# A change to a kernel

A Trainium2 kernel in Tile. Each change is traced through the code before it is run; then its result is given, and at the end why.

## The kernel

This version passes the check below. Parts that the changes do not touch are left out, as marked.

~~~python
from contextlib import ExitStack
import concourse.bass as bass
import concourse.tile as tile
from concourse import mybir
from concourse.bass import ds
from concourse.masks import make_identity
FP = mybir.dt.float32
I32 = mybir.dt.int32
AF = mybir.ActivationFunctionType
ALU = mybir.AluOpType
AX = mybir.AxisListType
PSUM = bass.MemoryType.PSUM
SUM_MIN, SUM_MAX = 1e-25, 1e30
def general_path(tc: tile.TileContext, a: dict, out: bass.AP):
    ctx = ExitStack()
    with ctx:
        nc = tc.nc
        x = a["x"]
        B, H, W, C = x.shape
        N = H * W
        P = 128
        NB = N // P
        CH = 1024
        NCH = N // CH
        const = ctx.enter_context(tc.tile_pool(name="const", bufs=1))
        small = ctx.enter_context(tc.tile_pool(name="small", bufs=4))
# ... lines 27 to 30 left out
        p_p = ctx.enter_context(tc.tile_pool(name="p", bufs=9))
        pt_p = ctx.enter_context(tc.tile_pool(name="pt", bufs=3))
        o_p = ctx.enter_context(tc.tile_pool(name="o", bufs=2))
        ps_s = ctx.enter_context(tc.tile_pool(name="ps_s", bufs=2, space=PSUM))
        ps_t = ctx.enter_context(tc.tile_pool(name="ps_t", bufs=2, space=PSUM))
        ps_o = ctx.enter_context(tc.tile_pool(name="ps_o", bufs=2, space=PSUM))
        def s_tile():
            return ps_s.tile([P, CH], FP, tag="s", name="s")
        def t_tile():
            return ps_t.tile([P, 512], FP, tag="t", name="t")
        def o_tile():
            return ps_o.tile([P, 512], FP, tag="o", name="o")
# ... lines 43 to 50 left out
        def ctile(shape, name):
            return const.tile(shape, FP, tag=name, name=name)
        def column(dst, src):
            nc.scalar.dma_start(dst, src.rearrange("(c o) -> c o", o=1))
        def rows(dst, src):
            nc.scalar.dma_start(dst, src.partition_broadcast(dst.shape[0]))
        ident = ctile([P, P], "ident")
        make_identity(nc, ident)
        ones = ctile([C, C], "ones")
# ... lines 60 to 64 left out
        for base, mult in ((0, 1), (C // 8 - 1, -1)):
# ... lines 66 to 70 left out
        def twice(name, src):
            t = ctile([C, 2, C], name)
            for i in range(2):
                nc.scalar.dma_start(t[:, i, :], src)
            return t.rearrange("p i f -> p (i f)")
# ... lines 76 to 80 left out
        wq0, wk0 = twice("wq0", a["L0_conv_Wq"]), twice("wk0", a["L0_conv_Wk"])
        bq0, bk0 = column_twice("bq0", a["L0_conv_bq"]), column_twice("bk0", a["L0_conv_bk"])
        wv0 = ctile([C, C], "wv0")
# ... lines 84 to 90 left out
        gw2, gb2 = ctile([C, C], "gw2"), ctile([C, C], "gb2")
        rows(gw2, a["L2_conv_gn_w"])
        rows(gb2, a["L2_conv_gn_b"])
        bqk2 = ctile([P, 2, C], "bqk2")
        rows(bqk2[:, 0, :], a["L2_conv_bq"])
        rows(bqk2[:, 1, :], a["L2_conv_bk"])
        bv2 = column_twice("bv2", a["L2_conv_bv"])
        bp2 = ctile([C, 1], "bp2")
        column(bp2, a["L2_conv_bp"])
        wq3, wk3 = twice("wq3", a["L3_conv_wq"]), twice("wk3", a["L3_conv_wk"])
        bq3, bk3 = column_twice("bq3", a["L3_conv_bq"]), column_twice("bk3", a["L3_conv_bk"])
        wv3 = ctile([C, C], "wv3")
        nc.scalar.dma_start(wv3, a["L3_conv_wv"])
        bv3 = ctile([P, C], "bv3")
        rows(bv3, a["L3_conv_bv"])
        wp3 = ctile([C + 1, C], "wp3")
        nc.scalar.dma_start(wp3[:C, :], a["L3_conv_wp"])
        nc.scalar.dma_start(wp3[C : C + 1, :], a["L3_conv_bp"].rearrange("(o c) -> o c", o=1))
        g3, b3 = ctile([C, 1], "g3"), ctile([C, 1], "b3")
        column(g3, a["L3_conv_gamma"])
        column(b3, a["L3_conv_beta"])
        wl2 = ctile([C, 4, C], "wl2")
# ... lines 113 to 117 left out
        w2 = ctile([C, 3, C], "w2")
# ... lines 119 to 121 left out
        wqk2 = w2[:, 0:2, :].rearrange("p i f -> p (i f)")
        wv2 = w2[:, 2, :]
        wp2 = ctile([P, C], "wp2")
        nc.vector.tensor_copy(wp2[:C, :], wt[:C, 3, :])
        nc.vector.tensor_copy(wp2[C:, :], wt[:C, 3, :])
        def spectral(n, dsts):
# ... lines 128 to 132 left out
            def col(name):
# ... lines 134 to 161 left out
        D8, D2 = C // 8, C // 2
# ... lines 163 to 171 left out
        def scores(dst, q, blk, k, c, kk, step):
            for i in range(2):
                r = slice(i * step, i * step + kk)
                nc.tensor.matmul(
                    dst[:, ds(i * 512, 512)],
                    q[r, ds(blk * P, P)],
                    k[r, ds(c * CH + i * 512, 512)],
                    start=True, stop=True,
                )
        def project(dst, w, rhs, m, evacuate):
            for c in range(NCH):
                s = s_tile()
                for i in range(2):
                    nc.tensor.matmul(
                        s[:m, ds(i * 512, 512)], w, rhs[:, ds(c * CH + i * 512, 512)],
                        start=True, stop=True,
                    )
                evacuate(c, dst, s)
        def biased(bias):
            def evacuate(c, dst, s):
                if c % 2 == 0:
                    nc.vector.tensor_scalar(dst[:, ds(c * CH, CH)], s, bias, None, ALU.add)
                else:
                    nc.scalar.activation(dst[:, ds(c * CH, CH)], s, AF.Identity, bias=bias)
# ... lines 196 to 204 left out
        def attention(q, k, v, kk, step, nch, d, group, finish):
            units = NB * nch
            st = {}
            nms, os, on = {}, {}, {}
# ... lines 209 to 248 left out
            def combine(blk, o):
# ... lines 250 to 252 left out
                if i == 0:
                    on[g] = o_p.tile([P, group, d], FP, tag=f"on{d}", name="on")
                if nch == 1:
                    total = o[:, 0, :]
                else:
                    least = small.tile([P, 1], FP, tag="least", name="least")
# ... lines 259 to 265 left out
                    total = small.tile([P, d], FP, tag="total", name="total")
                    nc.vector.tensor_reduce(total, ow.rearrange("p c f -> p f c"), AX.X, ALU.add)
                rz = small.tile([P, 1], FP, tag="rz", name="rz")
# ... lines 269 to 282 left out
        def transposed(o, d, name):
# ... lines 284 to 286 left out
            oT = o_p.tile([d, 512], FP, tag=name, name=name)
# ... lines 288 to 293 left out
        def layer0(xin):
            xT = xa("x0")
# ... lines 296 to 305 left out
            acc = [o_tile(), o_tile(), t_tile(), t_tile()]
            LAG = 6
            ps, vs, nms, zs = {}, {}, {}, {}
            for u in range(NB * NCH + LAG):
                if u < NB * NCH:
# ... lines 311 to 320 left out
                    if c == NCH - 1:
                        least = small.tile([P, 1], FP, tag="least", name="least")
# ... lines 323 to 326 left out
                        rz = small.tile([P, 1], FP, tag="rz", name="rz")
# ... lines 328 to 354 left out
        def layer1(x1):
# ... lines 356 to 366 left out
            M = N // 4
# ... lines 368 to 374 left out
            def finish(i, o):
                oT = transposed(o, D2 + 1, "oT1")
                cols = ds(i * 512, 512)
                t = t_tile()
                nc.tensor.matmul(t[:C, :], wo1, oT, start=True, stop=True)
                nc.vector.scalar_tensor_tensor(
                    x2[:, cols], t[:C, :], sigma1, x1[:, cols], ALU.mult, ALU.add
                )
# ... lines 383 to 388 left out
        def layer2(x2):
# ... lines 390 to 414 left out
            xn = xa("xn2").rearrange("p (h c) -> p h c", c=H)
# ... lines 416 to 450 left out
            def finish(g, o):
                for r in range(2):
                    t = t_tile()
                    rr = slice(r * C, (r + 1) * C)
                    nc.tensor.matmul(t[:C, :], wp2[rr, :], o[rr, :, 0:H], start=True, stop=True)
                    nc.vector.scalar_tensor_tensor(
                        x3v[:, r, 8 * g : 8 * g + 8, :], t[:C, :].rearrange("p (t c) -> p t c", c=H), bp2,
                        x2v[:, r, 8 * g : 8 * g + 8, :], ALU.add, ALU.add,
                    )
            attention(q, k, v, H, H, NCH, H + 1, 8, finish)
            return x3
        def layer3(x3, dst):
# ... lines 463 to 484 left out
            def finish(g, o):
                oT = transposed(o, C + 1, "oT3")
                t = t_tile().rearrange("p (i f) -> p i f", f=C)
                for i in range(4):
                    nc.tensor.matmul(t[:, i, :], oT[:, ds(i * P, P)], wp3, start=True, stop=False)
                    nc.tensor.matmul(
                        t[:, i, :], h[:, ds((g * 4 + i) * P, P)], ident[:C, :C], start=False, stop=True
                    )
                y = o_p.tile([P, 4, C], FP, tag="y", name="y")
                nc.vector.tensor_copy(y, t[:, 0:4, :])
                nc.sync.dma_start(dst[:, g * 4 : g * 4 + 4, :], y)
# ... lines 496 to 504 left out
def fast_path(tc: tile.TileContext, a: dict, out: bass.AP, bad):
    nc = tc.nc
    x = a["x"]
    B, H, W, C = x.shape
    N = H * W
    P = 128
    W2 = W // 2
    S = N // 2
    NC = S // 512
    NB = N // P
    D8, D2 = C // 8, C // 2
    MID, END = 0, 1
    ctx = ExitStack()
# ... lines 518 to 529 stand in the diff
    quarter = lambda q: slice(q * 32, q * 32 + 32)
    chunk = lambda c: ds(c * 512, 512)
    wide = lambda j: ds(j * 1024, 1024)
    every = slice(0, P)
    def tokens(ap):
        return ap.rearrange("(k r) (i w) c -> r w k i c", r=4, i=2)
    def load_x(st):
        st["xin"] = t = x_tile("xin").rearrange("p (k i c) -> p k i c", i=2, c=C)
        src = tokens(x[st["b"]])
# ... lines 539 to 541 left out
    def ctile(shape, name):
        return const.tile(shape, FP, tag=name, name=name)
    load = [nc.scalar.dma_start]
    def column(name, src, reps=2):
        t = ctile([P, 1], name)
        n = P // reps
        for i in range(reps):
            load[0](t[i * n : (i + 1) * n, :], src.rearrange("(c o) -> c o", o=1))
        return t
    def rows(dst, src):
        load[0](dst, src.partition_broadcast(dst.shape[0]))
    def diagonal(name, src):
        t = ctile([P, P], name)
        nc.gpsimd.memset(t, 0.0)
        for i in range(2):
            load[0](t[half(i), half(i)], src)
        return t
    def fourfold(name, src):
        t = ctile([P, P], name)
        for i in range(2):
            for j in range(2):
                load[0](t[half(i), half(j)], src)
        return t
    state = [{"b": b} for b in range(B)]
    load_x(state[0])
    ident = ctile([P, P], "ident")
# ... lines 568 to 587 stand in the diff
        n = src.shape[-1]
        t = small.tile([P, W2], FP, tag="newton", name="newton")[:, 0:n]
        nc.gpsimd.tensor_tensor(dst, src, minus_half[:, 0:n], ALU.pow)
        nc.vector.tensor_tensor(t, dst, dst, ALU.mult)
        nc.vector.tensor_tensor(t, t, src, ALU.mult)
        nc.vector.tensor_scalar(t, t, -0.5, 1.5, ALU.mult, ALU.add)
        nc.vector.tensor_tensor(dst, dst, t, ALU.mult)
    now = [0]
    due, before, urgent = {}, {}, []
    back = {"gen": iter(()), "at": None, "credit": 0.0, "tempo": 1.0}
    def background(tempo, *phases):
        def pieces():
            for ph in phases:
                yield from ph
        assert back["at"] is None
        back.update(gen=pieces(), credit=0.0, tempo=tempo)
        back["at"] = next(back["gen"], None)
# ... lines 605 to 615 left out
    def step(first=None):
        back["credit"] = min(back["credit"] + back["tempo"], 2.0)
        for f in before.pop(now[0], ()):
            f()
        if first is not None:
            first()
        work = due.pop(now[0], [])
        for n, f in enumerate(work):
            if n == len(work) // 2:
                advance(MID)
            f()
        if not work:
            advance(MID)
        advance(END)
        now[0] += 1
    def until(st, *names):
        while not all(n in st for n in names):
            yield MID
    def evacuate(on, dst, src, bias=None):
        if on == "DVE":
            if bias is None:
                nc.vector.tensor_copy(dst, src)
            else:
                nc.vector.tensor_scalar(dst, src, bias, None, ALU.add)
        elif bias is None:
            nc.scalar.copy(dst, src)
        else:
            nc.scalar.activation(dst, src, AF.Identity, bias=bias)
    def project_stacked(on, dst, w, rhs, bias=None):
        for j in range(NC // 2):
            yield MID
            s = s_tile()
# ... lines 648 to 663 stand in the diff
            s = s_tile()
            for k in range(8):
                nc.tensor.matmul(s[:, ds(k * P, P)], rhs[:, ds((g * 8 + k) * P, P)], w, start=True, stop=True)
            nc.vector.tensor_tensor(
                v[:, g * 16 : g * 16 + 16, :], s.rearrange("p (k f) -> p k f", f=C),
                bias.unsqueeze(1).to_broadcast([P, 16, C]), ALU.add,
            )
    def before0(on, st):
        xin = st.pop("xin")
        xT = st["x"] = x_tile("xT")
        for g in range(2):
            yield MID
            s = s_tile()
# ... lines 677 to 693 stand in the diff
                zs[m] = small.tile([P, NC], FP, tag="z0", name="z0")
            s = s_tile()
# ... lines 696 to 702 stand in the diff
            nc.scalar.activation(p, s, AF.Exp, accum_out=zs[m][:, c : c + 1])
            if c == NC - 1:
                nc.vector.tensor_reduce(zsum[:, m : m + 1], zs.pop(m), AX.X, ALU.add)
                nc.vector.reciprocal(rz[:, m : m + 1], zsum[:, m : m + 1])
        def scale(t):
            vs = scaled[t] = z_p.tile([P, C], FP, tag="vs", name="vs", bufs=1)
# ... lines 709 to 714 left out
        def add(t, e, n, vs):
            if 0 <= t < pairs:
                m, c = divmod(2 * t + n, NC)
                if m == 0 and e == 0:
                    acc[c] = acc_tile()
                for i in range(2):
                    nc.tensor.matmul(
                        acc[c][half(i), :], vs[half(e), :], ps[2 * t + n][half(e), chunk(i)],
                        start=(m == 0 and e == 0), stop=(m == NB - 1 and e == 1),
                    )
                    yield
        def adds(t, n):
            lower, upper = add(t, 0, n, scaled[t]), add(t - 1, 1, n, scaled[t])
            for row_tile in (lower, upper) * 3:
                next(row_tile, None)
            if n == 1:
                del scaled[t]
                for u in (2 * t - 2, 2 * t - 1):
                    ps.pop(u, None)
        def finish():
# ... lines 735 to 743 stand in the diff
            g = start + t + 3
            before.setdefault(g, []).append(lambda t=t: scale(t))
            due.setdefault(g, []).extend([lambda t=t, n=n: adds(t, n) for n in range(2)])
        due[start + pairs + 3].append(finish)
# ... lines 748 to 754 stand in the diff
        yield from project_stacked(on, th, wth1, x1)
        M = N // 4
        NK = M // P
        rest = x_tile("pg")
        pg, g = rest[:, 0:M], rest[:, M : M + NK * 32].rearrange("p (k f) -> p k f", f=32)
        for c in range(NC):
            yield MID
            s = s_tile()
# ... lines 763 to 779 left out
        ps, accs, zaccs, os = {}, {}, {}, {}
        def scores(j, k):
            ss = [s_tile() for e in range(2)]
            for e in range(2):
                for i in range(2):
                    r = slice((2 * e + i) * 32, (2 * e + i) * 32 + D8)
                    nc.tensor.matmul(ss[e][:, chunk(i)], pg[r, ds(k * P, P)], th[r, chunk(2 * j + e)], start=True, stop=True)
            ps[j, k] = pk = [p_tile() for e in range(2)]
            for e in range(2):
                nc.scalar.activation(pk[e], ss[e], AF.Exp)
# ... lines 790 to 813 stand in the diff
                nc.tensor.matmul(
# ... lines 815 to 856 stand in the diff
            c, j = divmod(u, NB)
            s = s_tile()
# ... lines 859 to 865 stand in the diff
            nc.scalar.activation(p, s, AF.Exp)
            if j == 1:
                zaccs[c] = z_p.tile([P, 1024], FP, tag="zacc", name="zacc")
            if j >= 1:
                nc.vector.tensor_tensor(zaccs[c], ps[u - 1] if j == 1 else zaccs[c], p, ALU.add)
        def then(u):
            c, j = divmod(u, NB)
# ... lines 873 to 875 left out
            for e in range(2):
                for i in range(2):
                    nc.tensor.matmul(
                        accs[c][e][half(i), :], v[half(e), j, :], p[half(e), chunk(i)],
                        start=(j == 0), stop=(j == NB - 1),
                    )
            if j == NB - 1:
                o = os[c] = o_tile("o")
# ... lines 884 to 900 stand in the diff
            due.setdefault(g, []).extend([lambda u=u: then(u) for u in (2 * t, 2 * t + 1)])
        for t in range(pairs):
            step(lambda: (first(2 * t), first(2 * t + 1)))
        return 0
    def before2(on, st):
        x2 = st["x"]
        G = H // 2
        xc, xn = x_tile("xc"), x_tile("xn")
        grouped = lambda ap: ap.rearrange("p (g r) -> p g r", r=S // G)
        small_tile = lambda name: small.tile([P, G], FP, tag=name, name=name)
        halves = [(slice(i * G // 2, (i + 1) * G // 2), wide(i)) for i in range(2)]
        stat, mean = small_tile("stat2"), small_tile("mean2")
        for gs, sl in halves:
            yield MID
            nc.vector.tensor_reduce(stat[:, gs], grouped(x2[:, sl]), AX.X, ALU.add)
        yield MID
        t = s_tile()[:, 0:G]
        nc.tensor.matmul(t, avg2, stat, start=True, stop=True)
# ... lines 919 to 925 stand in the diff
        stat = small_tile("stat2")
        yield MID
        for gs, sl in halves:
            yield MID
            if on == "ACT":
                nc.scalar.activation(xn[:, sl], xc[:, sl], AF.Square)
            else:
                nc.vector.tensor_tensor(xn[:, sl], xc[:, sl], xc[:, sl], ALU.mult)
# ... lines 934 to 942 left out
        nc.vector.tensor_tensor(
            fac, gw2.rearrange("p (g j) -> p g j", j=2), rstd.unsqueeze(2).to_broadcast([P, G, 2]), ALU.mult
        )
        xn = xn.rearrange("p (w h) -> p w h", h=H)
        xcv, fac = xc.rearrange("p (h w) -> p h w", w=W2), fac.rearrange("p g j -> p (g j)")
        for i in range(2):
            hs = slice(i * H // 2, (i + 1) * H // 2)
            yield MID
            nc.vector.tensor_tensor(
# ... lines 952 to 983 stand in the diff
        for g in range(2):
            yield MID
            s = s_tile()
            for i in range(2):
                for e in range(2):
                    nc.tensor.matmul(
# ... lines 990 to 1023 stand in the diff
        col = lambda name: small.tile([P, 1], FP, tag=name, name=name)
        stat = small.tile([P, 2], FP, tag="stat3", name="stat3")
        sums, mean = col("sums3"), col("mean3")
        for i in range(2):
            yield MID
            nc.vector.tensor_reduce(stat[:, i : i + 1], h[:, wide(i)], AX.X, ALU.add)
        yield MID
        nc.vector.tensor_tensor(sums, stat[:, 0:1], stat[:, 1:2], ALU.add)
        t = s_tile()[:, 0:1]
        nc.tensor.matmul(t, avg3, sums, start=True, stop=True)
# ... lines 1034 to 1046 left out
        sums = col("sums3")
        nc.vector.tensor_tensor(sums, stat[:, 0:1], stat[:, 1:2], ALU.add)
        yield MID
        t = s_tile()[:, 0:1]
        nc.tensor.matmul(t, avg3, sums, start=True, stop=True)
        var, fac = col("var3"), col("fac3")
        nc.vector.tensor_scalar(var, t, 1e-3, None, ALU.add)
        inverse_root(fac, var)
        nc.vector.tensor_tensor(fac, fac, g3, ALU.mult)
# ... lines 1056 to 1091 stand in the diff
            out=avg16, in_=avg16, compare_op=ALU.is_ge, fill=0.0, base=base,
            pattern=[[-mult * D8, 16], [0, D8]], channel_multiplier=mult,
        )
    avg3 = ctile([P, 2, 8, D8], "avg3")
    for i in range(2):
        nc.gpsimd.tensor_tensor(avg3[:, i, :, :], avg16[:, 0:8, :], avg16[:, 8:16, :], ALU.add)
    avg3 = avg3.rearrange("p i g j -> p (i g j)")
# ... lines 1099 to 1118 stand in the diff
    w2 = ctile([P, 4, C], "w2")
    wqk2 = w2[:, 0:2, :].rearrange("p i f -> p (i f)")
    wv2, wp2 = w2[:, 2, :], w2[:, 3, :]
    wth1, wpg1 = ctile([P, P], "wth1"), ctile([P, P], "wpg1")
    wo1 = [ctile([P, P], f"wo1_{e}") for e in range(2)]
    for t in (wth1, wpg1, *wo1):
        nc.gpsimd.memset(t, 0.0)
    spectra = (
        ("theta", [(wth1[half(q % 2), q * 32 : q * 32 + D8], half(q % 2), slice(0, D8)) for q in range(4)]),
        ("phi", [(wpg1[:, q * 32 : q * 32 + D8], every, slice(0, D8)) for q in range(4)]),
        ("g", [(wpg1[:, q * 32 + D8 : q * 32 + 2 * D8], every, slice(q * D8, q * D8 + D8)) for q in range(4)]),
        ("o", [(wo1[q // 2][quarter(q), half(q % 2)], quarter(q), slice(0, C)) for q in range(4)]),
    )
    at = 10 * C
    loaded = {}
# ... lines 1134 to 1156 stand in the diff
            inverse_root(dst, t)
            nc.vector.tensor_tensor(dst, dst, t, ALU.mult)
            nc.vector.tensor_scalar(dst, dst, 1e-12, None, ALU.add)
            nc.vector.reciprocal(dst, dst)
        for n, dsts in spectra:
            w, u, s, vb = loaded[n]
            r, d = a["L1_conv_w_" + n].shape
            col = lambda name: small.tile([P, 1], FP, tag=name, name=name)
# ... lines 1165 to 1181 left out
            nc.vector.tensor_reduce(sq, u, AX.X, ALU.add)
            inverse_norm(rn, sq)
            nc.vector.tensor_scalar(u, s, rn, None, ALU.mult)
            nc.vector.tensor_tensor(u, s, u, ALU.mult)
            nc.vector.tensor_reduce(rs, u, AX.X, ALU.add)
            nc.vector.reciprocal(rs, rs)
            if n == "o":
# ... lines 1189 to 1194 stand in the diff
    def alone(*phases):
# ... lines 1196 to 1230 stand in the diff
    free = layer2(s3, free)
    drain()
    background(0.6, before3("ACT", s3))
    free = layer3(s2, free)
    drain()
# ... lines 1236 to 1247 stand in the diff
    nc.tensor.matmul(t[0:1, 0:1], least[:, 0:1], ones[:, 0:1], start=True, stop=True)
    nc.vector.tensor_copy(bad, t[0:1, 0:1])
    ctx.close()
def conv_seq_kernel(tc: tile.TileContext, a: dict, out: bass.AP):
    nc = tc.nc
    with tc.tile_pool(name="flag", bufs=1) as flag:
# ... lines 1254 to 1289 left out
~~~

## The check

Each version is built for the chip and then run in the instruction-level simulator with its race detector on. The run must end, and the outputs must be finite and agree with the reference within bounds. A version can fail by a data race, a semaphore race, a deadlock, NaN or inf, wrong values, a read of memory that it has not written, or a refusal by the build. The simulator fills memory that was never written with NaN and refuses most reads of bytes that still belong to an earlier tile. Tile gives a tile its slot at its first write; tiles of one tag take their slots in the order in which the code first writes them, while other ready work may be reordered; a deadlock over slots is found when the kernel is built.

## Change 1, to the kernel above

~~~diff
--- before.py
+++ after.py
@@ -518,12 +518,11 @@
     ctx.enter_context(tc.manual_schedule())
     pool = lambda name, bufs, **kw: ctx.enter_context(tc.tile_pool(name=name, bufs=bufs, **kw))
     const, small = pool("const", 1), pool("small", 2)
-    x_p, xx_p, p_p, z_p, o_p = pool("x", 10), pool("xx", 3), pool("p", 10), pool("z", 2), pool("o", 2)
+    x_p, p_p, z_p, o_p = pool("x", 13), pool("p", 14), pool("z", 2), pool("o", 2)
     ps_s, ps_a = pool("ps_s", 2, space=PSUM), pool("ps_a", 4, space=PSUM)
     s_tile = lambda: ps_s.tile([P, 1024], FP, tag="s", name="s")
     acc_tile = lambda: ps_a.tile([P, 512], FP, tag="a", name="acc")
     x_tile = lambda name: x_p.tile([P, S], FP, tag="x", name=name)
-    twofold = lambda name: xx_p.tile([P, 2, S], FP, tag="xx", name=name)
     p_tile = lambda: p_p.tile([P, 1024], FP, tag="p", name="p")
     o_tile = lambda name: o_p.tile([P, 512], FP, tag=name, name=name)
     half = lambda i: slice(i * C, (i + 1) * C)
@@ -568,20 +567,46 @@
     make_identity(nc, ident)
     ones = ctile([P, P], "ones")
     nc.gpsimd.memset(ones, 1.0)
-    wq0, wk0, wv0 = fourfold("wq0", a["L0_conv_Wq"]), diagonal("wk0", a["L0_conv_Wk"]), diagonal("wv0", a["L0_conv_Wv"])
-    bq0, bk0 = column("bq0", a["L0_conv_bq"]), column("bk0", a["L0_conv_bk"])
+    def twice(dst, src):
+        for i in range(2):
+            load[0](dst[half(i), :], src)
+    scratch = x_tile("scratch")
+    form = {}
+    def load_form(n, at, wq, wk, bq):
+        w, b = scratch[:, at : at + P].rearrange("p (j f) -> p j f", j=2), scratch[0:C, at + P : at + P + 1]
+        twice(w[:, 0, :], wq)
+        twice(w[:, 1, :], wk)
+        load[0](b, bq.rearrange("(c o) -> c o", o=1))
+        form[n] = w, b, scratch[0:C, at + P + 1 : at + 3 * P + 1].rearrange("p (j f) -> p j f", j=2)
+    def quadratic_form(n, factor):
+        w, b, wT = form[n]
+        t = s_tile()
+        for j in range(2):
+            nc.tensor.transpose(t[0:C, ds(j * P, P)], w[:, j, :], ident)
+        nc.vector.tensor_copy(wT, t[0:C, 0 : 2 * P].rearrange("p (j f) -> p j f", j=2))
+        yield MID
+        t = s_tile()
+        nc.tensor.matmul(t[:, 0:P], wT[:, 0, :], wT[:, 1, :], start=True, stop=True)
+        nc.tensor.matmul(t[:, 512:513], wT[:, 1, :], b, start=True, stop=True)
+        A, col = blocks[n]
+        for i in range(2):
+            nc.vector.tensor_scalar(A[half(i), half(i)], t[half(i), half(i)], factor, None, ALU.mult)
+        nc.vector.tensor_scalar(col, t[:, 512:513], factor, None, ALU.mult)
+    blocks = {n: (ctile([P, P], f"A{n}"), ctile([P, 1], f"Ab{n}")) for n in (0, 3)}
+    load_form(0, 0, a["L0_conv_Wq"], a["L0_conv_Wk"], a["L0_conv_bq"])
+    wv0 = diagonal("wv0", a["L0_conv_Wv"])
     bv0, gamma0 = ctile([P, C], "bv0"), ctile([P, 1], "gamma0")
     rows(bv0, a["L0_conv_bv"])
     rows(gamma0, a["L0_conv_gamma"])
+    for n in (0, 3):
+        nc.gpsimd.memset(blocks[n][0], 0.0)
+    NCHECK = B * (NB + 2 + 2 * NC * 8)
+    all_z, all_r = ctile([P, NCHECK], "all_z"), ctile([P, NCHECK], "all_r")
     checks = [0]
-    MAXCHECK = 64
-    total_z, total_r = ctile([P, MAXCHECK], "total_z"), ctile([P, MAXCHECK], "total_r")
-    nc.gpsimd.memset(total_z, 0.0)
-    nc.gpsimd.memset(total_r, 0.0)
-    def check_columns():
-        n = checks[0]
-        checks[0] += 1
-        return total_z[:, n : n + 1], total_r[:, n : n + 1]
+    def check_columns(n):
+        i = checks[0]
+        checks[0] += n
+        return all_z[:, i : i + n], all_r[:, i : i + n]
     minus_half = ctile([P, W2], "minus_half")
     nc.gpsimd.memset(minus_half, -0.5)
     def inverse_root(dst, src):
@@ -648,16 +673,11 @@
             for i in range(2):
                 nc.tensor.matmul(s[:, chunk(i)], w, rhs[:, chunk(2 * j + i)], start=True, stop=True)
             evacuate(on, dst[:, wide(j)], s, bias)
-    def project_twice(on, dst, w, rhs, bias):
-        for c in range(NC):
-            yield MID
-            s = s_tile()
-            for i in range(2):
-                for d in range(2):
-                    nc.tensor.matmul(
-                        s[half(d), chunk(i)], w[half(i), half(d)], rhs[half(i), chunk(c)], start=True, stop=True
-                    )
-            evacuate(on, dst[:, :, chunk(c)], s.rearrange("p (i f) -> p i f", i=2), bias)
+    def swapped(name, t):
+        o = x_tile(name)
+        for i in range(2):
+            nc.sync.dma_start(o[half(i), :], t[half(1 - i), :])
+        return o
     def values(v, w, rhs, bias):
         for g in range(2):
             yield MID
@@ -677,17 +697,16 @@
             for i in range(8):
                 nc.tensor.transpose(s[:, ds(i * P, P)], xin[:, g * 8 + i, :, :].rearrange("p i c -> p (i c)"), ident)
             evacuate(on, xT[:, wide(g)], s)
-        st["q"], st["k"] = twofold("q"), x_tile("k")
-        yield from project_twice(on, st["q"], wq0, xT, bq0)
-        yield from project_stacked(on, st["k"], wk0, xT, bk0)
+        q = x_tile("q")
+        yield from project_stacked(on, q, blocks[0][0], xT, blocks[0][1])
+        st["q"] = q, swapped("q_swapped", q)
         st["v"] = x_tile("v").rearrange("p (j f) -> p j f", f=C)
         yield from values(st["v"], wv0, xT, bv0)
     def layer0(st):
-        q, k, v = st.pop("q"), st.pop("k"), st.pop("v")
+        q, k, v = st.pop("q"), st["x"], st.pop("v")
         pairs = NB * NC // 2
         acc, ps, zs, scaled = {}, {}, {}, {}
-        zsum = small.tile([P, NB], FP, tag="zsum", name="zsum")
-        rz = small.tile([P, NB], FP, tag="rz", name="rz")
+        zsum, rz = check_columns(NB)
         def first(u):
             m, c = divmod(u, NC)
             if c == 0:
@@ -696,7 +715,7 @@
             for i in range(2):
                 for e in range(2):
                     nc.tensor.matmul(
-                        s[half(e), chunk(i)], q[half(i), m % 2, ds(m // 2 * P + e * C, C)], k[half(i), chunk(c)],
+                        s[half(e), chunk(i)], q[(m + i) % 2][half(i), ds(m // 2 * P + e * C, C)], k[half(i), chunk(c)],
                         start=True, stop=True,
                     )
             p = ps[u] = p_tile()
@@ -735,9 +754,6 @@
             xT = st["x"]
             for c in range(NC):
                 nc.vector.scalar_tensor_tensor(xT[:, chunk(c)], acc.pop(c), gamma0, xT[:, chunk(c)], ALU.mult, ALU.add)
-            z, r = check_columns()
-            nc.vector.tensor_reduce(z, zsum, AX.X, ALU.add)
-            nc.vector.tensor_reduce(r, rz, AX.X, ALU.add)
             st["done0"] = True
         start = now[0]
         for t in range(pairs + 1):
@@ -748,7 +764,7 @@
         for t in range(pairs):
             step(lambda: (first(2 * t), first(2 * t + 1)))
         return start + pairs + 4
-    def layer1(on, st):
+    def layer1(on, st, bank):
         yield from until(st, "done0")
         x1 = st["x"]
         th = x_tile("th")
@@ -790,24 +806,28 @@
             if k == 1:
                 zaccs[j] = x_tile("zacc1").rearrange("p (e f) -> p e f", e=2)
             if k >= 1:
-                for e, engine in enumerate((nc.vector, nc.gpsimd)):
+                for e in range(2):
                     z = zaccs[j][:, e, :]
-                    engine.tensor_tensor(z, ps[j, 0][e] if k == 1 else z, pk[e], ALU.add)
+                    nc.vector.tensor_tensor(z, ps[j, 0][e] if k == 1 else z, pk[e], ALU.add)
         def add(j, k):
-            if k == 0:
+            if k == (NK - 1 if bank else 0):
+                os[j] = o_tile("o1")
+            if k == 0 and bank:
                 accs[j] = acc_tile()
+            acc = accs[j] if bank else s_tile()[:, 0:512]
             for q in range(4):
                 nc.tensor.matmul(
-                    accs[j][quarter(q), :], g[:, k, :], ps[j, k][q // 2][:, chunk(q % 2)],
-                    start=(k == 0), stop=(k == NK - 1),
+                    acc[quarter(q), :], g[:, k, :], ps[j, k][q // 2][:, chunk(q % 2)],
+                    start=(k == 0 or not bank), stop=(k == NK - 1 or not bank),
                 )
             if k > 0:
                 del ps[j, k]
             if k == 1:
                 del ps[j, 0]
-            if k == NK - 1:
-                os[j] = o_tile("o")
-                nc.scalar.copy(os[j], accs.pop(j))
+            if not bank and k > 0:
+                nc.vector.tensor_tensor(os[j], os[j], acc, ALU.add)
+            elif not bank or k == NK - 1:
+                nc.scalar.copy(os[j], acc)
         def normalise(j):
             z = s_tile()[:, 0:512]
             for q in range(4):
@@ -815,42 +835,49 @@
                     z[quarter(q), :], ones[:, 0:32], zaccs[j][:, q // 2, chunk(q % 2)], start=True, stop=True
                 )
             del zaccs[j]
-            divide(os[j], z)
+            r = o_tile("r")
+            z_column, r_column = check_columns(1)
+            nc.scalar.activation(r, z, AF.Copy, accum_out=z_column)
+            for i in range(4):
+                yield MID
+                nc.vector.reciprocal(r[:, ds(i * P, P)], r[:, ds(i * P, P)])
+            yield MID
+            nc.vector.tensor_tensor(os[j], os[j], r, ALU.mult)
+            nc.scalar.activation(r, r, AF.Copy, accum_out=r_column)
         def last(j):
             s = s_tile()
             for e in range(2):
                 nc.tensor.matmul(s[:, chunk(e)], wo1[e], os[j], start=True, stop=True)
             del os[j]
             nc.vector.scalar_tensor_tensor(x1[:, wide(j)], s, bo1, x1[:, wide(j)], ALU.add, ALU.add)
+        def finish(j):
+            yield MID
+            yield from normalise(j)
+            yield MID
+            yield MID
+            last(j)
+        end = None
         todo = [(j, k) for j in range(2) for k in range(NK)]
-        for n, (j, k) in enumerate(todo):
+        for n in range(len(todo) + 1):
+            if n and not bank:
+                yield MID
+                add(*todo[n - 1])
             yield END
-            scores(j, k)
-            if n:
+            if n < len(todo):
+                scores(*todo[n])
+            if n and bank:
                 add(*todo[n - 1])
-            if j == 1 and k == 0:
+            if n == NK:
+                end = finish(0)
+                next(end)
+            elif end is not None:
                 yield MID
-                normalise(0)
-            if j == 1 and k == 3:
-                yield MID
-                last(0)
-        yield END
-        add(1, NK - 1)
-        yield MID
-        normalise(1)
-        yield MID
-        yield MID
-        last(1)
+                end = end if next(end, None) is not None else None
+        assert end is None
+        yield from finish(1)
         st["done1"] = True
-    def divide(o, z):
-        r = o_p.tile([P, 512], FP, tag="r", name="r", bufs=1)
-        zc, rc = check_columns()
-        nc.scalar.activation(r, z, AF.Copy, accum_out=zc)
-        for i in range(2):
-            nc.vector.reciprocal(r[:, ds(i * 256, 256)], r[:, ds(i * 256, 256)])
-        nc.vector.tensor_tensor(o, o, r, ALU.mult)
-        nc.scalar.activation(r, r, AF.Copy, accum_out=rc)
-    def attention(q, k, v, finish, not_before, name, st):
+    def attention(st, last, not_before, name):
+        q, k, v = st.pop("q"), st.pop("k"), st.pop("v")
         ps, accs, zaccs, os = {}, {}, {}, {}
         pairs = NC * NB // 2
         def first(u):
@@ -859,7 +886,7 @@
             for i in range(2):
                 for e in range(2):
                     nc.tensor.matmul(
-                        s[half(e), chunk(i)], k[half(i), j % 2, ds(j // 2 * P + e * C, C)], q[half(i), chunk(c)],
+                        s[half(e), chunk(i)], k[(j + i) % 2][half(i), ds(j // 2 * P + e * C, C)], q[half(i), chunk(c)],
                         start=True, stop=True,
                     )
             p = ps[u] = p_tile()
@@ -884,17 +911,31 @@
                 acc = accs.pop(c)
                 nc.scalar.copy(o, acc[0])
                 nc.vector.tensor_tensor(o, o, acc[1], ALU.add)
-                urgent.append((now[0] + 2, lambda: normalise(c)))
-                for d, f in enumerate(finish):
-                    urgent.append((now[0] + 5 + 2 * d, lambda f=f: f(c, os)))
+                urgent.append((now[0] + 2, lambda: sums(c)))
+                urgent.append((now[0] + 4, lambda: turn(c)))
+                urgent.append((now[0] + 6, lambda: last(c, os.pop(c))))
                 if c == NC - 1:
-                    urgent.append((now[0] + 5 + 2 * len(finish), lambda: st.update({name: True})))
-        def normalise(c):
+                    urgent.append((now[0] + 6, lambda: st.update({name: True})))
+        def sums(c):
             z = s_tile()[:, 0:512]
             for i in range(2):
                 nc.tensor.matmul(z[half(i), :], ones[:, 0:C], zaccs[c][:, chunk(i)], start=True, stop=True)
             del zaccs[c]
-            divide(os[c], z)
+            os[c] = os[c], o_tile("r")
+            nc.scalar.copy(os[c][1], z)
+        def turn(c):
+            s = s_tile()
+            for n, t in enumerate(os.pop(c)):
+                for i in range(4):
+                    nc.tensor.transpose(s[:, ds((n * 4 + i) * P, P)], t[:, ds(i * P, P)], ident)
+            o, z = s[:, 0:512], s[:, 512:1024].rearrange("p (n f) -> p n f", f=C)[:, :, 0]
+            z_columns, r_columns = check_columns(2 * 4)
+            nc.vector.tensor_copy(z_columns, z)
+            nc.vector.reciprocal(r_columns, z_columns)
+            t = os[c] = o_p.tile([P, 2 * 4, C], FP, tag="turned", name="turned")
+            nc.vector.tensor_tensor(
+                t, o.rearrange("p (n f) -> p n f", f=C), r_columns.unsqueeze(2).to_broadcast([P, 2 * 4, C]), ALU.mult
+            )
         start = now[0]
         for t in range(pairs):
             g = max(start + t + 2, not_before + t // 2)
@@ -919,7 +960,7 @@
         nc.vector.tensor_copy(mean, t)
         for gs, sl in halves:
             yield MID
-            nc.gpsimd.tensor_tensor(
+            nc.vector.tensor_tensor(
                 grouped(xc[:, sl]), grouped(x2[:, sl]), mean[:, gs].unsqueeze(2).to_broadcast([P, G // 2, S // G]),
                 ALU.subtract,
             )
@@ -952,32 +993,23 @@
                 xn[:, :, hs].rearrange("p w h -> p h w"), xcv[:, hs, :],
                 fac[:, hs].unsqueeze(2).to_broadcast([P, H // 2, W2]), ALU.mult,
             )
-        for i in range(2):
-            ws = slice(i * W2 // 2, (i + 1) * W2 // 2)
-            yield MID
-            nc.gpsimd.tensor_tensor(
-                xn[:, ws, :], xn[:, ws, :], gb2.unsqueeze(1).to_broadcast([P, W2 // 2, H]), ALU.add
-            )
-        q, k = st["q"], st["k"] = x_tile("q"), twofold("k")
+        q, k = x_tile("q"), x_tile("k")
         for g in range(W2 // 4):
             yield MID
             s = s_tile().rearrange("p (i w j f) -> p i w j f", i=2, w=4, j=2)
             for w in range(4):
                 for i in range(2):
-                    for d in range(2):
-                        nc.tensor.matmul(
-                            s[half(d), i, w, :, :].rearrange("p j f -> p (j f)"),
-                            xn[half(i), 4 * g + w, :], wqk2[half(i), :], start=True, stop=True,
-                        )
+                    nc.tensor.matmul(
+                        s[half(i), i, w, :, :].rearrange("p j f -> p (j f)"),
+                        xn[half(i), 4 * g + w, :], wqk2[half(i), :], start=True, stop=True,
+                    )
             for i in range(2):
-                nc.vector.tensor_tensor(
-                    q[half(i), ds(g * 256, 256)].rearrange("p (w f) -> p w f", f=C), s[half(i), i, :, 0, :],
-                    bq2[half(i), :].unsqueeze(1).to_broadcast([C, 4, C]), ALU.add,
-                )
-                nc.vector.tensor_tensor(
-                    k[:, i, ds(g * 256, 256)].rearrange("p (w f) -> p w f", f=C), s[:, i, :, 1, :],
-                    bk2.unsqueeze(1).to_broadcast([P, 4, C]), ALU.add,
-                )
+                for j, t in enumerate((q, k)):
+                    nc.vector.tensor_tensor(
+                        t[half(i), ds(g * 256, 256)].rearrange("p (w f) -> p w f", f=C), s[half(i), i, :, j, :],
+                        bqk2[half(i), j, :].unsqueeze(1).to_broadcast([C, 4, C]), ALU.add,
+                    )
+        st["q"], st["k"] = q, (k, swapped("k_swapped", k))
         v = x_tile("v").rearrange("p (t i h) -> p t i h", i=2, h=H)
         st["v"] = v.rearrange("p t i h -> p (t i) h")
         xe = xn.rearrange("p (t e) h -> p e t h", e=2)
@@ -990,34 +1022,28 @@
                         s[half(e), chunk(i)], wv2[half(i), :], xe[half(i), e, 8 * g : 8 * g + 8, :],
                         start=True, stop=True,
                     )
-            evacuate(
-                on, v[:, 8 * g : 8 * g + 8, :, :].rearrange("p t i h -> p i t h"),
-                s.rearrange("p (i t h) -> p i t h", i=2, h=H), bv2,
-            )
+            for i in range(2):
+                nc.vector.tensor_tensor(
+                    v[:, 8 * g : 8 * g + 8, i, :], s[:, chunk(i)].rearrange("p (t h) -> p t h", h=H),
+                    bv2.unsqueeze(1).to_broadcast([P, 8, H]), ALU.add,
+                )
     def layer2(st, not_before):
         view = lambda ap: ap.rearrange("p (h t e) -> p e t h", e=2, h=H)
         xv = view(st["x"])
-        def turn(c, hold):
-            o = hold.pop(c)
-            t = s_tile()[:, 0:512]
-            for i in range(4):
-                nc.tensor.transpose(t[:, ds(i * P, P)], o[:, ds(i * P, P)], ident)
-            hold[c] = oT = o_p.tile([P, 4, 2, H], FP, tag="turned", name="oT")
-            nc.scalar.copy(oT, t.rearrange("p (t i h) -> p t i h", t=4, i=2))
-        def last(c, hold):
-            oT = hold.pop(c)
+        def last(c, t):
+            t = t.rearrange("p (t i) h -> p t i h", i=2)
             s = s_tile()
             for e in range(2):
                 for i in range(2):
                     nc.tensor.matmul(
-                        s[half(i), ds(e * 512, 256)], wp2[half(e), :], oT[half(e), :, i, :], start=True, stop=True
+                        s[half(i), ds(e * 512, 256)], wp2[half(e), :], t[half(e), :, i, :], start=True, stop=True
                     )
             for e in range(2):
                 nc.vector.scalar_tensor_tensor(
                     xv[:, e, 4 * c : 4 * c + 4, :], s[:, ds(e * 512, 256)].rearrange("p (t h) -> p t h", h=H), bp2,
                     xv[:, e, 4 * c : 4 * c + 4, :], ALU.add, ALU.add,
                 )
-        return attention(st.pop("q"), st.pop("k"), st.pop("v"), [turn, last], not_before, "done2", st)
+        return attention(st, last, not_before, "done2")
     def before3(on, st):
         yield from until(st, "done2")
         h = st["x"]
@@ -1056,36 +1082,33 @@
         for i in range(2):
             yield MID
             nc.vector.tensor_scalar(h[:, wide(i)], h[:, wide(i)], fac, b3, ALU.mult, ALU.add)
-        st["q"], st["k"] = x_tile("q"), twofold("k")
-        yield from project_twice(on, st["k"], wk3, h, bk3)
-        yield from project_stacked(on, st["q"], wq3, h, bq3)
+        st["k"] = h, swapped("h_swapped", h)
+        st["q"] = x_tile("q")
+        yield from project_stacked(on, st["q"], blocks[3][0], h, blocks[3][1])
         st["v"] = x_tile("v").rearrange("p (j f) -> p j f", f=C)
         yield from values(st["v"], wv3, h, bv3)
+        hT = st["x"] = x_tile("hT")
+        for g in range(2):
+            yield MID
+            s = s_tile()
+            for i in range(8):
+                nc.tensor.transpose(s[:, ds(i * P, P)], h[:, ds((g * 8 + i) * P, P)], ident)
+            evacuate(on, hT[:, wide(g)], s)
     def layer3(st, not_before):
-        h = st["x"]
+        hT = st.pop("x").rearrange("p (n f) -> p n f", f=C)
         dst = tokens(out[st["b"]])
-        def project(c, hold):
-            o = hold.pop(c)
-            t = s_tile()[:, 0:512]
-            nc.tensor.matmul(t, wp3, o, start=True, stop=True)
-            hold[c] = y = o_tile("turned")
-            nc.vector.scalar_tensor_tensor(y, t, bp3, h[:, chunk(c)], ALU.add, ALU.add)
-        def store(c, hold):
-            y = hold.pop(c)
-            t = s_tile()[:, 0:512]
-            for i in range(4):
-                nc.tensor.transpose(t[:, ds(i * P, P)], y[:, ds(i * P, P)], ident)
-            yT = o_p.tile([P, 4, 2, C], FP, tag="yT", name="yT")
-            nc.scalar.copy(yT, t.rearrange("p (k i c) -> p k i c", k=4, i=2))
+        def last(c, t):
+            nc.vector.tensor_tensor(t, t, hT[:, 8 * c : 8 * c + 8, :], ALU.add)
+            t = t.rearrange("p (k i) c -> p k i c", i=2)
             for r in range(4):
                 for i in range(2):
-                    nc.sync.dma_start(dst[r, :, 4 * c : 4 * c + 4, i, :], yT[r * W2 : (r + 1) * W2, :, i, :])
-        return attention(st.pop("q"), st.pop("k"), st.pop("v"), [project, store], not_before, "done3", st)
+                    nc.sync.dma_start(dst[r, :, 4 * c : 4 * c + 4, i, :], t[r * W2 : (r + 1) * W2, :, i, :])
+        return attention(st, last, not_before, "done3")
     load[0] = nc.sync.dma_start
     avg2 = ctile([P, P], "avg2")
     nc.gpsimd.memset(avg2, 1.0 / (2 * N))
-    scratch = x_tile("scratch")
-    avg16 = scratch[:, 0:P].rearrange("p (g j) -> p g j", j=D8)
+    scratch2 = x_tile("scratch2")
+    avg16 = scratch2[:, 0:P].rearrange("p (g j) -> p g j", j=D8)
     nc.gpsimd.memset(avg16, 1.0 / (D8 * N))
     for base, mult in ((0, 1), (D8 - 1, -1)):
         nc.gpsimd.affine_select(
@@ -1099,20 +1122,23 @@
     sigma1 = ctile([P, 1], "sigma1")
     rows(sigma1, a["L1_conv_sigma"])
     bo1 = column("bo1", a["L1_conv_b_o"])
-    gw2, gb2 = ctile([P, C], "gw2"), ctile([P, C], "gb2")
+    gw2, gb2 = ctile([P, C], "gw2"), column("gb2", a["L2_conv_gn_b"])
     rows(gw2, a["L2_conv_gn_w"])
-    rows(gb2, a["L2_conv_gn_b"])
-    bq2, bk2 = ctile([P, C], "bq2"), ctile([P, C], "bk2")
-    rows(bq2, a["L2_conv_bq"])
-    rows(bk2, a["L2_conv_bk"])
-    bv2, bp2 = column("bv2", a["L2_conv_bv"]), column("bp2", a["L2_conv_bp"])
-    wq3, wk3, wv3 = diagonal("wq3", a["L3_conv_wq"]), fourfold("wk3", a["L3_conv_wk"]), diagonal("wv3", a["L3_conv_wv"])
-    wp3 = diagonal("wp3", a["L3_conv_wp"])
-    bq3, bk3, bp3 = column("bq3", a["L3_conv_bq"]), column("bk3", a["L3_conv_bk"]), column("bp3", a["L3_conv_bp"])
-    bv3 = ctile([P, C], "bv3")
-    rows(bv3, a["L3_conv_bv"])
+    bqk2, bv2 = ctile([P, 2, C], "bqk2"), ctile([P, H], "bv2")
+    rows(bqk2[:, 0, :], a["L2_conv_bq"])
+    rows(bqk2[:, 1, :], a["L2_conv_bk"])
+    rows(bv2, a["L2_conv_gn_b"])
+    bv2c, bp2 = column("bv2c", a["L2_conv_bv"]), column("bp2", a["L2_conv_bp"])
+    load_form(3, 4 * P, a["L3_conv_wq"], a["L3_conv_wk"], a["L3_conv_bq"])
+    wv3, bv3 = ctile([P, P], "wv3"), ctile([P, C], "bv3")
+    nc.gpsimd.memset(wv3, 0.0)
+    wvp = scratch[:, 8 * P : 9 * P].rearrange("p (j f) -> p j f", j=2)
+    twice(wvp[:, 0, :], a["L3_conv_wv"])
+    load[0](wvp[0:C, 1, :], a["L3_conv_wp"])
+    load[0](scratch[0:C, 9 * P : 9 * P + 1], a["L3_conv_bv"].rearrange("(c o) -> c o", o=1))
+    rows(bv3, a["L3_conv_bp"])
     g3, b3 = column("g3", a["L3_conv_gamma"]), column("b3", a["L3_conv_beta"])
-    wl2 = scratch[0:C, P : P + 8 * C].rearrange("p (i j f) -> p i j f", i=4, j=2)
+    wl2 = scratch2[0:C, P : P + 8 * C].rearrange("p (i j f) -> p i j f", i=4, j=2)
     for i, n in enumerate(("Wq", "Wk", "Wv", "Wp")):
         for j in range(2):
             load[0](wl2[:, i, j, :], a["L2_conv_" + n])
@@ -1134,23 +1160,47 @@
     for n, dsts in spectra:
         w_d, u_d = a["L1_conv_w_" + n], a["L1_conv_u_" + n]
         r, d = w_d.shape
-        w, u = scratch[:, at : at + d], scratch[:, at + d : at + 2 * d]
+        w, u = scratch2[:, at : at + d], scratch2[:, at + d : at + 2 * d]
         for i in range(P // r):
             load[0](w[i * r : (i + 1) * r, :], w_d)
         rows(u, u_d)
-        loaded[n] = (w, u, scratch[:, at + 2 * d : at + 3 * d], scratch[:, at + 3 * d : at + 3 * d + P])
+        loaded[n] = (w, u, scratch2[:, at + 2 * d : at + 3 * d], scratch2[:, at + 3 * d : at + 3 * d + P])
         at += 3 * d + P
     assert at <= S
     def constants():
         nc.vector.tensor_tensor(bo1, bo1, sigma1, ALU.mult)
-        for t in (bq2, wq3, bq3):
-            nc.vector.tensor_scalar(t, t, 0.125, None, ALU.mult)
+        nc.vector.tensor_scalar(bqk2[:, 0, :], bqk2[:, 0, :], 0.125, None, ALU.mult)
         yield MID
         wt = s_tile()[:, 0 : 4 * C].rearrange("p (i f) -> p i f", f=C)
         for i in range(4):
             nc.tensor.transpose(wt[:, i, :], wl2[:, i, :, :].rearrange("p j f -> p (j f)"), ident[:C, :C])
         nc.vector.tensor_copy(w2, wt)
         nc.vector.tensor_scalar(w2[:, 0, :], w2[:, 0, :], 0.125, None, ALU.mult)
+        yield MID
+        t = s_tile()
+        nc.tensor.matmul(t[:, 0 : 2 * C], ones[0:C, :], w2[0:C, 0:2, :].rearrange("p j f -> p (j f)"), start=True, stop=True)
+        for d in range(2):
+            nc.tensor.matmul(t[half(d), 512:513], w2[0:C, 2, :], ones[0:C, 0:1], start=True, stop=True)
+        flat = bqk2.rearrange("p j f -> p (j f)")
+        nc.vector.scalar_tensor_tensor(flat, t[:, 0 : 2 * C], gb2, flat, ALU.mult, ALU.add)
+        row_sum = small.tile([P, 1], FP, tag="row_sum", name="row_sum")
+        nc.vector.tensor_copy(row_sum, t[:, 512:513])
+        nc.vector.tensor_scalar(bv2, bv2, row_sum, bv2c, ALU.mult, ALU.add)
+        yield MID
+        yield from quadratic_form(3, 0.125)
+        yield MID
+        wvT, bvb = scratch[0:C, 10 * P : 11 * P], scratch[0:C, 11 * P : 12 * P]
+        t = s_tile()
+        nc.tensor.transpose(t[0:C, 0:P], wvp[:, 0, :], ident)
+        nc.vector.tensor_copy(wvT, t[0:C, 0:P])
+        nc.vector.tensor_scalar(bvb, ones[0:C, :], scratch[0:C, 9 * P : 9 * P + 1], None, ALU.mult)
+        yield MID
+        t = s_tile()
+        nc.tensor.matmul(t[:, 0:C], wvT, wvp[0:C, 1, :], start=True, stop=True)
+        nc.tensor.matmul(t[:, 512 : 512 + C], bvb, wvp[0:C, 1, :], start=True, stop=True)
+        for i in range(2):
+            nc.vector.tensor_copy(wv3[half(i), half(i)], t[half(i), 0:C])
+        nc.vector.tensor_tensor(bv3, bv3, t[:, 512 : 512 + C], ALU.add)
         def inverse_norm(dst, squares):
             t = small.tile([P, 1], FP, tag="squares", name="squares")
             nc.vector.tensor_scalar(t, squares, 1e-37, None, ALU.max)
@@ -1189,6 +1239,8 @@
                 nc.vector.tensor_tensor(rs, rs, sigma1, ALU.mult)
             for dst, part, cols in dsts:
                 nc.vector.tensor_scalar(dst, w[part, cols], rs[part, :], None, ALU.mult)
+    def pause(n):
+        yield from [MID] * n
     def loads(st):
         yield MID
         load_x(st)
@@ -1196,35 +1248,32 @@
         background(1.0, *phases)
         drain()
     s0, s1, s2, s3 = state
-    alone(before0("DVE", s0))
-    background(1.0, constants(), loads(s1), iter([MID] * 6), before0("DVE", s1))
+    alone(quadratic_form(0, 1.0), before0("DVE", s0))
+    background(0.9, constants(), loads(s1), pause(6), before0("DVE", s1), loads(s2))
     layer0(s0)
     drain()
-    while due:
-        step()
-    alone(layer1("ACT", s0))
-    background(0.7, before2("DVE", s0), loads(s2))
+    background(2.0, layer1("DVE", s0, False), before2("DVE", s0))
     free = layer0(s1)
     drain()
-    background(1.1, layer1("ACT", s1), before0("ACT", s2))
+    background(0.3, before0("ACT", s2))
     free = layer2(s0, free)
     drain()
-    background(1.0, before3("DVE", s0), before2("DVE", s1))
+    background(2.0, layer1("DVE", s1, False), before3("DVE", s0))
     free = layer0(s2)
     drain()
-    background(0.8, layer1("ACT", s2))
+    background(0.6, before2("ACT", s1), loads(s3))
     free = layer3(s0, free)
     drain()
-    background(1.0, loads(s3), before2("ACT", s2), before0("ACT", s3))
+    background(0.3, before0("ACT", s3))
     free = layer2(s1, free)
     drain()
-    background(0.6, before3("DVE", s1))
+    background(2.0, layer1("DVE", s2, False), before3("DVE", s1))
     free = layer0(s3)
     drain()
-    background(0.8, layer1("ACT", s3))
+    background(1.5, layer1("ACT", s3, True), before2("ACT", s2))
     free = layer3(s1, free)
     drain()
-    background(0.7, before2("ACT", s3))
+    background(0.6, before2("ACT", s3))
     free = layer2(s2, free)
     drain()
     background(0.6, before3("ACT", s2))
@@ -1236,12 +1285,11 @@
     layer3(s3, free)
     while due or urgent:
         step()
-    assert checks[0] <= MAXCHECK
-    held = small.tile([P, MAXCHECK], FP, tag="held", name="held")
+    assert checks[0] == NCHECK
     least = small.tile([P, 2], FP, tag="least", name="least")
-    for i, (total, bound) in enumerate(((total_z, SUM_MAX), (total_r, 1.0 / SUM_MIN))):
-        nc.vector.tensor_scalar(held, total, bound, None, ALU.is_le)
-        nc.vector.tensor_reduce(least[:, i : i + 1], held, AX.X, ALU.min)
+    for i, (values_seen, bound) in enumerate(((all_z, SUM_MAX), (all_r, 1.0 / SUM_MIN))):
+        nc.vector.tensor_scalar(values_seen, values_seen, bound, None, ALU.is_le)
+        nc.vector.tensor_reduce(least[:, i : i + 1], values_seen, AX.X, ALU.min)
     nc.vector.tensor_tensor(least[:, 0:1], least[:, 0:1], least[:, 1:2], ALU.mult)
     nc.vector.tensor_scalar(least[:, 0:1], least[:, 0:1], -1.0, 1.0, ALU.mult, ALU.add)
     t = s_tile()
~~~

### Trace

1. Hunks, in order.
   - Pools: `x` 10→13 slots, `p` 10→14, `xx` removed.
   - `load_form`, `quadratic_form`: a `scratch` x tile, `blocks`. `all_z`/`all_r` replace the check totals.
   - `project_twice` becomes `swapped`, an SBUF to SBUF DMA.
   - before0/layer0: `q` is a pair of tiles, `k` is `st["x"]`.
   - layer1: optional `bank`, generator `finish`, tags `o1` and `r`.
   - attention: `sums`, `turn`, then `last`.
   - before2/layer2: `gb2` folded into biases, one projection per half.
   - before3/layer3: quadratic form, Wv·Wp folded, `hT`.
   - Constants, then the schedule at the end, where two `layer0` calls now run back to back. Final check in place.

2. Space. With H=W=C=64 (four states are unpacked, so B=4): S=2048, NC=4, NB=32. Bytes per partition before: x 80K + xx 48K + p 40K = 168K. After: x 104K + p 56K = 160K. Tags in `o` go from o 4K, r 2K, turned 4K, yT 4K to o, r, turned, o1 at 4K each: +2K. `all_z` and `all_r` are 392·4 bytes each, about 3.1K, against 0.5K. Removed weights roughly cancel the new ones. The total falls.

3. `quadratic_form(0)`. Transposing `w[:, j, :]` [128,64] gives `t[0:C, j*128..]`, so `wT[f,c]`. The matmul gives Wq·Wkᵀ [c,c'], and as lhsT it makes Σ_c x_c (WqWkᵀ)[c,c']. The column is Wk·bq. In layer0 the sum is over c for each row i (`zs[m][:, c]`), so the dropped bk·q_i is constant in each softmax row. Column 512 lies in the second bank. Off-diagonal A: who writes it? `nc.gpsimd.memset(blocks[n][0], 0.0)`. Scratch offsets: form 0 ends at 385, form 3 spans 512..897, wvp 1024..1152, bv at 1152, wvT 1280..1408, bvb 1408..1536. All are disjoint and below 2048.

4. `q[(m + i) % 2][half(i)]`. For m=0, i=0: the unswapped tile, half 0 tokens. For m=0, i=1: the swapped tile, where `o[half(1)] = t[half(0)]`, again half 0. For m=31, i=0: swapped, half 1 tokens; i=1: unswapped, half 1. This equals the old `q[half(i), m % 2]`. lhsT and rhs both start at half(i).

5. Check columns. layer0 takes 32, layer1 1·2, each attention 4·8=32, twice. 32+2+64 = 98 per image; `NCHECK` = 4·98 = 392, so the assert holds. Each column is written: `zsum[:, m]` for m 0..31, the two accumulators, and the eight copies.

6. layer1 generator. `finish(0)` yields 1 + 4 + 1 + 2 = 8 times. The first `next` is at n=8; the trips n=9..16 make eight more, the last one ending the generator. `next` returns MID = 0, and the test is `is not None`, so 0 does not end it early. `assert end is None` holds exactly. Without a bank, add(0,7) runs at n=8 before `finish(0)`; with a bank it also comes before it. Each unbanked add has start and stop true, k=0 copies into `os[j]`, and k=1..7 add on DVE with one PSUM input.

7. `p` slots. layer0 holds units 2T-8..2T+1, ten tiles. Unbanked layer1 holds ps[j,0] and ps[j,1], four tiles: at most 14. Banked layer1 holds four at most, beside layer3. layer3's delayed start holds ten at its step 4, where layer1 has only just seen `done0`, and eight at step 5: within 14.

8. layer0(s0): 4 + s1's 4 + the s2 input = 9. layer0(s1) with before2(s0): 4 + 1 + 7 = 12. layer3(s0): h, swapped, q, v, hT = 5, plus s2's x, plus before2(s1) at 7 = 13. layer3(s1): 5 + s3's x + 7 = 13. Within 13.

9. PSUM accumulators. layer0 takes all four. Is a banked layer1 beside it? No: `True` is passed only beside layer3, whose attention keeps two. Keeping `accs[j]` in the dict makes at most two more.

10. Back-to-back layer0. With `while due: step()` gone, and if `drain` (not printed) takes no steps, step start+67 holds scale(64) of s0 and scale(0) of s1 in `before`, then adds(64), finish and s1's adds. `vs` has `bufs=1`. Does the second `vs` write lock? It waits for the adds(64) matmuls on PE, traced later. PE's work ahead of them is scores of units 6 and 7, needing s tiles freed by ACT's exp and p slots (ten live). m=1 opened its `zs` tile a step earlier, so ACT awaits no DVE result traced after the blocked write. PE reaches adds(64) and the slot frees. The s1 accumulators need `finish`, which is earlier in `due`. No cycle appears, though `scale`'s body and the handling of manual order are left out.

11. attention `turn`. o and r fill both banks, eight [128,128] transposes. `z` takes column 0 of each 64, all equal, since `ones[:, 0:C]` fills the half. n = 2·block + half, matching `hT` and `(t i)`. The multiply has one PSUM input, and times +2, +4, +6 keep the order sums, turn, last.

12. layer2 folding. `xn` has h last, so q gains gb2[h]·Σ_c W[c,f]; `gb2` is a column over h and the ones matmul gives the sums, after w2[:,0] and the bias are both scaled by 0.125. v gains gb2[h]·Σ_c Wv[c,f] + bv[f]: `bv2` rows times `row_sum` plus `bv2c`. Two pointer scalars, both fp32. In `s[half(i), i, ...]` bank i is written only by row tile i, and only written halves are read. The Trainium skill's PSUM page says different row tiles must not meet in one bank; here they do not.

13. layer3 folding. wvT.T @ Wp = Wv·Wp, the bias is bv·Wp + bp, legal because the normalised weights sum to 1. The constant dropped from scores is per query. `hT` is transposed after the in-place scaling. `wvp[0:C, 1, :]` is loaded on the rows it is read from.

14. `until` loops need steps: `done0` and `done2` are set by due or urgent items within the first steps of the next layer, before `drain`. The former `alone(layer1(...))` is gone, so nothing spins.

15. Weighing. Algebra, indices, counts and slots agree. The riskiest new access is the second `vs` tile of step 10, whose write waits for `adds(64)`, which depend on nothing behind that write; next is the `p` bound of 14, met by `p_p` at exactly 14. A pass is forecast, with deadlock as the remaining risk.

Verdict before the run: it passes the check (chance of passing: 77 in 100).

### Result

The version passed the check. It also gave the right result on a Trainium2 chip.

## Why change 1 passed

A near version deadlocked:

~~~text
DeadlockException: Deadlock detected!
Tile b3_105 (needed by I-388, InstTensorScalarPtr from kernel.py::594) is waiting for a slot of tag 'b3' (without tag= or offset=, a tile's tag is its name) of pool 'const' (bufs=1); all of that tag's slots are held by b3_171.
Tile s_429 (needed by I-430, InstMatmult from kernel.py::717) is waiting for a slot of tag 's' (without tag= or offset=, a tile's tag is its name) of pool 'ps_s' (bufs=2); all of that tag's slots are held by s_383, s_417.
If the tiles on a line above must be live at the same time, raise bufs= for their tag or give some of them another tag.
  line 1334, in kernel: with _tile.TileContext(nc) as tc:
~~~

From that version to this one:

~~~diff
--- before.py
+++ after.py
@@ -519,5 +519,5 @@
     pool = lambda name, bufs, **kw: ctx.enter_context(tc.tile_pool(name=name, bufs=bufs, **kw))
     const, small = pool("const", 1), pool("small", 2)
-    x_p, p_p, z_p, o_p = pool("x", 16), pool("p", 10), pool("z", 2), pool("o", 2)
+    x_p, p_p, z_p, o_p = pool("x", 13), pool("p", 14), pool("z", 2), pool("o", 2)
     ps_s, ps_a = pool("ps_s", 2, space=PSUM), pool("ps_a", 4, space=PSUM)
     s_tile = lambda: ps_s.tile([P, 1024], FP, tag="s", name="s")
@@ -593,5 +593,5 @@
             nc.vector.tensor_scalar(A[half(i), half(i)], t[half(i), half(i)], factor, None, ALU.mult)
         nc.vector.tensor_scalar(col, t[:, 512:513], factor, None, ALU.mult)
-    blocks = {n: (ctile([P, P], f"A{n}"), ctile([P, 1], f"b{n}")) for n in (0, 3)}
+    blocks = {n: (ctile([P, P], f"A{n}"), ctile([P, 1], f"Ab{n}")) for n in (0, 3)}
     load_form(0, 0, a["L0_conv_Wq"], a["L0_conv_Wk"], a["L0_conv_bq"])
     wv0 = diagonal("wv0", a["L0_conv_Wv"])
@@ -1271,5 +1271,5 @@
     free = layer0(s3)
     drain()
-    background(1.5, before2("ACT", s2), layer1("ACT", s3, True))
+    background(1.5, layer1("ACT", s3, True), before2("ACT", s2))
     free = layer3(s1, free)
     drain()
~~~

The place where it could most easily have broken is a name. `ctile` uses its name as the tag, and `const` has `bufs=1`, so two const tiles with one name share a single slot. The new form needs a column for n=3, and the betas are already loaded by `column("b3", a["L3_conv_beta"])`. The line `ctile([P, 1], f"Ab{n}")` names the form's column `Ab3`, so the tags stay apart.

The near version wrote `f"b{n}"`, which gives a second `b3`. The beta tile is first written by its load during setup. The form's column is first written later, by `nc.vector.tensor_scalar(col, ...)` in `quadratic_form(3, 0.125)`. The message says exactly this: `b3_105`, needed by a TensorScalarPtr, waits while `b3_171` holds the slot. The beta tile is read by `before3` for every state, on the same engine as the column write and traced after it, and `tc.manual_schedule()` fixes that engine's order, so the slot cannot be freed first.

The second line of the message, tag `s` held by `s_383` and `s_417`, is likely a consequence: the stuck column write keeps its PSUM source alive, and a layer0 matmul lacks a slot.

The near version also differs in pool sizes and in the order of `layer1` and `before2`. The message ties neither to the deadlock. The rule comes from the message: without `tag=` or `offset=` a tile's tag is its name, and here `ctile` passes the name as tag.

The trace in hindsight. A count in step 8 is too high, harmlessly. It gives `before2` seven `x` tiles, but `xc` is last read before `q`, `k` and `v` are first written, so six are live at once and the peaks put at 13 are 12. The other steps hold, with the 14 of step 7 as an upper bound. The forecast rests on steps 3, 5, 6, 7 and 8; of their sums these recount: 98 checks per image and 392 in all, nine calls of `next` for eight yields, at most ten plus four `p` tiles. The trace never compared the const names, though `Ab3` beside `b3` was the one place shown to deadlock; step 3 treats the form without its tag.

Step 2 took H=W=C=64 from unprinted shapes. Step 10 rested on the left-out `drain` and `scale` body, and the layer3 part of step 7 on the left-out `advance`. The pass settles that the build finds no cycle over `vs`, `p` or `x` slots. The separate chip run gave the right result.

To carry over. When a change adds tiles whose names are built by an f-string to a pool with `bufs=1`, expand every name and compare it with the tags already in that pool, looking for one whose tile is read until late in the kernel.
